# Degree counting on GpSimd split into two bf16 half-arrays with separate update chains, and the fold and clearing code that follows

A Trainium2 kernel in raw Bass, reviewed for correctness before it was run.

## The reference

~~~python
import numpy as np
import jax
import jax.numpy as jnp
def _softmax(x, axis=-1):
    return jax.nn.softmax(x, axis=axis)
def _gelu(x):
    return jax.nn.gelu(x, approximate=True)
def _silu(x):
    return jax.nn.silu(x)
def _sigmoid(x):
    return jax.nn.sigmoid(x)
def _layernorm(x, axis=-1, eps=1e-05):
    m = jnp.mean(x, axis=axis, keepdims=True)
    v = jnp.var(x, axis=axis, keepdims=True)
    return (x - m) / jnp.sqrt(v + eps)
def _scatter_add(tgt, idx, src, axis=0):
    return tgt.at[idx].add(src)
def _segment_sum(src, seg, n):
    return jax.ops.segment_sum(src, seg, n)
kernel_name = 'mk_gnn_resnorm_d2_gnn_r16_531f1e'
def setup_inputs(seed: int=0):
    np.random.seed(seed)
    _w = jnp.asarray
    def _rec_inputs():
        import jax
        import jax.numpy as jnp
        _gk = jax.random.key(seed)
        x = -0.000202 + 1 * jax.random.normal(jax.random.fold_in(_gk, 1), (6250, 64), jnp.float32)
        src = jax.random.randint(jax.random.fold_in(_gk, 2), (200000,), 0, 6250, jnp.int32)
        dst = jax.random.randint(jax.random.fold_in(_gk, 3), (200000,), 0, 6250, jnp.int32)
        _o = jnp.argsort(dst, stable=True)
        src = src[_o]
        dst = dst[_o]
        edge_attr3_2x64 = jax.random.uniform(jax.random.fold_in(_gk, 12), (200000, 2, 64), jnp.float32, 0.0, 1)
        return (x, src, dst, edge_attr3_2x64)
    x, src, dst, edge_attr3_2x64 = _rec_inputs()
    def _L0_gnn_setup():
        import jax, jax.numpy as jnp
        import numpy as np
        BETA = 0.2
        GAMMA = 0.95
        N_NODES = 6250
        N_EDGES = 100000
        D = 64
        key = jax.random.key(seed)
        k1, k2, k3, k4 = jax.random.split(key, 4)
        z = jax.random.normal(k1, (N_NODES, D), dtype=jnp.float32)
        e = jax.random.uniform(k2, (N_EDGES, 2, D), dtype=jnp.float32)
        src = jax.random.randint(k3, (N_EDGES,), 0, N_NODES, dtype=jnp.int64)
        dst = jax.random.randint(k4, (N_EDGES,), 0, N_NODES, dtype=jnp.int64)
        return {'z': z, 'e': e, 'src': src, 'dst': dst}
    _L0_gnn_all = _L0_gnn_setup()
    _L0_gnn_in = {k: v for k, v in _L0_gnn_all.items() if k in ()}
    del _L0_gnn_all
    def _L1_gnn_setup():
        import jax, jax.numpy as jnp
        import numpy as np
        N_NODES = 3125
        N_EDGES = 25000
        FEAT = 64
        HEADS = 4
        key = jax.random.key(seed)
        k = jax.random.split(key, 7)
        x = jax.random.normal(k[0], (N_NODES, FEAT), dtype=jnp.float32)
        edge_index = jax.random.randint(k[1], (2, N_EDGES), 0, N_NODES, dtype=jnp.int32)
        s = 1.0 / np.sqrt(FEAT)
        Wq = jax.random.normal(k[2], (HEADS, FEAT, FEAT), dtype=jnp.float32) * s
        Wk = jax.random.normal(k[3], (HEADS, FEAT, FEAT), dtype=jnp.float32) * s
        Wv = jax.random.normal(k[4], (HEADS, FEAT, FEAT), dtype=jnp.float32) * s
        Wout = jax.random.normal(k[5], (FEAT, FEAT), dtype=jnp.float32) * s
        return {'x': x, 'Wq': Wq, 'Wk': Wk, 'Wv': Wv, 'Wout': Wout, 'edge_index': edge_index}
    _L1_gnn_all = _L1_gnn_setup()
    _L1_gnn_in = {k: v for k, v in _L1_gnn_all.items() if k in ('Wq', 'Wk', 'Wv', 'Wout')}
    del _L1_gnn_all
    return {'x': x, 'src': src, 'dst': dst, 'edge_attr3_2x64': edge_attr3_2x64, 'L1_gnn_Wq': _L1_gnn_in['Wq'], 'L1_gnn_Wk': _L1_gnn_in['Wk'], 'L1_gnn_Wv': _L1_gnn_in['Wv'], 'L1_gnn_Wout': _L1_gnn_in['Wout']}
def reference(x, src, dst, edge_attr3_2x64, L1_gnn_Wq, L1_gnn_Wk, L1_gnn_Wv, L1_gnn_Wout):
    import jax
    import jax.numpy as jnp
    def _L0_gnn_ref(z, e, src, dst):
        import jax, jax.numpy as jnp
        import numpy as np
        BETA = 0.2
        GAMMA = 0.95
        N_NODES = 6250
        N_EDGES = 100000
        D = 64
        n = z.shape[0]
        zmax = jnp.max(z, axis=-1, keepdims=True)
        e0 = e[:, 0, :]
        e1 = e[:, 1, :]
        q = GAMMA * zmax[src] * e1 + e0
        sum_q = jax.ops.segment_sum(q, dst, num_segments=n)
        sum_ac = jax.ops.segment_sum(e1, dst, num_segments=n)
        z_new = BETA * z + (1.0 - BETA) * sum_q / (sum_ac + 1e-06)
        deg = jax.ops.segment_sum(jnp.ones(dst.shape, dtype=z.dtype), dst, num_segments=n)
        return jnp.where(deg[:, None] > 0, z_new, z)
    def _L1_gnn_ref(x, Wq, Wk, Wv, Wout, edge_index):
        import jax, jax.numpy as jnp
        import numpy as np
        N_NODES = 3125
        N_EDGES = 25000
        FEAT = 64
        HEADS = 4
        sender, receiver = (edge_index[0], edge_index[1])
        n = x.shape[0]
        scale = x.shape[1] ** (-0.5)
        Q = jnp.einsum('nf,hfd->hnd', x, Wq)
        K = jnp.einsum('nf,hfd->hnd', x, Wk)
        V = jnp.einsum('nf,hfd->hnd', x, Wv)
        s = jnp.einsum('hef,hef->eh', Q[:, receiver], K[:, sender]) * scale
        m = jax.ops.segment_max(s, receiver, num_segments=n)
        p = jnp.exp(s - m[receiver])
        denom = jax.ops.segment_sum(p, receiver, num_segments=n)
        alpha = p / denom[receiver]
        msg = alpha.T[:, :, None] * V[:, sender]
        agg = jax.vmap(lambda mh: jax.ops.segment_sum(mh, receiver, num_segments=n))(msg)
        out = jnp.nan_to_num(agg.mean(axis=0))
        return x + out @ Wout
    edge_index = jnp.stack([src, dst])
    x = _layernorm(x + _L0_gnn_ref(x, edge_attr3_2x64, src, dst), axis=-1)
    x = _layernorm(x + _L1_gnn_ref(x, L1_gnn_Wq, L1_gnn_Wk, L1_gnn_Wv, L1_gnn_Wout, edge_index), axis=-1)
    return x
_drawn_inputs = setup_inputs
def setup_inputs(seed=0):
    import zlib
    import numpy as np
    out = dict(_drawn_inputs(seed))
    spreads = {}
    factors = {}
    for name, (base, spread) in spreads.items():
        noise = np.random.default_rng([zlib.crc32(name.encode()), seed]).standard_normal(out[name].shape)
        drawn = base * np.exp(spread * noise) if base else spread * noise
        out[name] = jnp.asarray(drawn.astype(out[name].dtype))
    for name, factor in factors.items():
        out[name] = (out[name] * factor).astype(out[name].dtype)
    return out
~~~

## The kernel before

This version passed the check below.

Parts that the change does not touch are left out, as marked.

~~~python
from contextlib import ExitStack
import numpy as np
import concourse.bass as bass
from concourse import mybir
ALU = mybir.AluOpType
ACT = mybir.ActivationFunctionType
F32 = mybir.dt.float32
BF16 = mybir.dt.bfloat16
I32 = mybir.dt.int32
AX_X = mybir.AxisListType.X
P = 128
CPP = 4
CH = P * CPP
BETA, GAMMA = 0.2, 0.95
MASKED = -1.0e30
NO_MAX = 1.0e25
FMAX = 3.4028234663852886e38
def gnn_resnorm_kernel(nc, x, src, dst, edge, Wq, Wk, Wv, Wout, out):
    N, D = x.shape
    E = src.shape[0]
    H = Wq.shape[0]
    NB = -(-N // P)
    NPAD = NB * P
    GN = P // H // 2
    NG = NPAD // GN
    NW = NG // 2
    WPB = P // (2 * GN)
    HP = P // 2
    D2 = 2 * D
    EW = D2 + 1
    FULL = E // CH
    SJ = 2 * CPP
    SC = P * SJ
    NS = -(-E // SC)
    TAIL = (E - (NS - 1) * SC) // CPP
    S1 = 7
    UN = 28
    HEAD = UN
    RQ = 7
    W = 24
    QT = 32
    LANES = NB
    S2 = 8
    SB = 3
# ... lines 45 to 47 left out
    NCH = FULL + 1
    NC = -(-NCH // S2) * S2
    NBL = NC // S2
    EPAD = NC * CH
    TP_ = NC // CPP
    assert NS % UN == 0 and UN % S1 == 0 and UN % HB4 == 0 and NS % 2 == 0 and HEAD > 3 and HB4 * SJ * 2 * W + CH <= S2 * CPP * D and SJ * NB + 4 * W <= CH and UN % (4 * RQ) == 0 and 0 < TAIL <= P and (E - (NS - 1) * SC) % CPP == 0 and NC % CPP == 0
    assert NS * SC == EPAD and 2 * TP_ == NS and (NCH - H2) % U2 == 0 and NBL > SB and E - FULL * CH > 0 and (E - FULL * CH) % CPP == 0 and 2 * W <= D and TP_ % 16 == 2 and NS % 4 == 0
    UG = -(-NB // 4)
    assert NB % 4 == 1
    LAST = N - (NB - 1) * P
    ctx = ExitStack()
    with ctx:
        def sb(name, shape, dt=F32):
            return ctx.enter_context(nc.sbuf_tensor(name, shape, dt))
        def pb(name):
            return ctx.enter_context(nc.psum_tensor(name, [P, 512], F32))
        def sem(name):
            return ctx.enter_context(nc.semaphore(name))
        dst_turned = nc.dram_tensor("dst_turned", [EPAD], F32, kind="Internal").ap()
        codes_dram = nc.dram_tensor("codes_dram", [3, EPAD + 4 * SC], BF16, kind="Internal").ap()
        x1_dram = nc.dram_tensor("x1_dram", [NPAD, D], F32, kind="Internal").ap()
        visits_dram = nc.dram_tensor("visits_dram", [7 * NC], I32, kind="Internal").ap()
        big = sb("big", [P, (NW + 1) * P])
        AN = NPAD + 2 * W
        ta = (NW + 1) * P - 2 * AN
        acc = big[:, ta:ta + 2 * AN].rearrange("p (q n) -> p q n", q=2)
        t0 = 0
        e_sb = [big[:, t0 + k * SC:t0 + (k + 1) * SC].rearrange("p (h c e) -> p h c e", h=2, c=CPP) for k in range(S1)]
        RE = CPP * CH
# ... lines 77 to 84 left out
        U = big[0:D, :]
        assert t1 + 2 * RE <= ta and 3 * RE <= S1 * SC and NB * D <= 2 * RE
        x1 = sb("x1", [P, NB * D])
        x1v = x1[:, :].rearrange("p (b d) -> p b d", d=D)
        tmpv = tmp[:, :].rearrange("p (b d) -> p b d", d=D)
        stat = sb("stat", [P, 4 * NB])
        ident = sb("ident", [P, P])
        lohi = sb("lohi", [TP_, 4 * CPP])
        lohi_i = sb("lohi_i", [TP_, 12 * CPP], I32)
        wide = sb("wide", [TP_, 2 * CPP])
        wide_i = sb("wide_i", [TP_, 2 * CPP], I32)
        visits = sb("visits", [1, 7 * NC + 4], I32)
        words = sb("words", [TP_, 4 * CPP], I32)
        wv = sb("wv", [P, H, D])
        wo = sb("wo", [P, D])
        A = sb("A", [P, H, D])
        present_w = sb("present_w", [P, NB])
        eps = sb("eps", [P, 1])
        O = sb("O", [P, (NW + 1) * D])
        l_st = sb("l_st", [P, NW + 1])
        nm_st = sb("nm_st", [P, NW + 1])
        present = O[:, 0:AN]
        o1 = AN
        rel_all = O[:, o1:o1 + (NS + 2) * SJ].rearrange("p (s j) -> p s j", j=SJ)
        rel = rel_all[:, 0:NS, :]
        o2 = o1 + (NS + 2) * SJ
        o3 = o2 + (NS + 2) * SJ // 2
        hi_col = O[:, o2:o3].bitcast(BF16).rearrange("p (s j) -> p s j", j=SJ)
        rows = [O[:, o3 + k * CH:o3 + (k + 1) * CH].bitcast(BF16) for k in range(RQ)]
        assert o3 + RQ * CH <= (NW + 1) * D
        HB = RE // 2
        row_a, row_b, sq_a, row_q = (O[0:TP_, k * HB:(k + 1) * HB].bitcast(BF16) for k in range(4))
        dst_raw = O[0:TP_, 4 * HB:4 * HB + RE].bitcast(I32)
        assert 4 * HB + RE <= AN
        XS = sb("XS", [P, S2 * CPP * D])
        hi_i = XS[0:TP_, 0:RE].bitcast(I32)
        hz = [XS[:, k * SJ * 2 * W:(k + 1) * SJ * 2 * W].rearrange("p (j w) -> p j w", j=SJ) for k in range(HB4)]
        dst_bs = sb("dst_bs", [P, 4 * CH], I32)
        dst_b = [big[D:96, k * S2 * CH:(k + 1) * S2 * CH] for k in range(SB)]
        idx2 = [dst_bs[:, 3 * CH + k * S2 * CPP:3 * CH + (k + 1) * S2 * CPP] for k in range(SB)]
        assert SB * S2 * CH <= ta and SB * S2 * CPP <= CH
        dst_perm = big[0:TP_, t1 + RE:t1 + 2 * RE]
        XT = [sb(f"XT{k}", [96, CH]) for k in range(2)] + [dst_bs[0:96, 0:CH].bitcast(F32)]
        wq, wk, wqT, wkT = (XT[k][0:D, a:a + H * D].rearrange("f (h d) -> f h d", h=H) for k in range(2) for a in (0, H * D))
# ... lines 129 to 134 left out
        PTX = PmX
# ... lines 136 to 144 left out
        nm_old = sb("nm_old", [P, 2])
        alpha = sb("alpha", [P, 2])
        rsum = sb("rsum", [P, 2])
        near = [t.bitcast(BF16) for t in (dst_bs[:, 0:CH], dst_bs[:, CH:2 * CH], XS[:, S2 * CPP * D - CH:S2 * CPP * D], dst_bs[:, 3 * CH:4 * CH])]
        picked = PmPT[:, :].rearrange("p (s e) -> p s e", s=2)[:, :, 0:SJ * LANES]
        HH = SJ * LANES // 2
        hi_hot = [t.bitcast(BF16) for t in (PmX[:, 0:2 * HH], big[:, t1 + 2 * RE:t1 + 2 * RE + 2 * HH])]
        assert t1 + 2 * RE + 2 * HH <= ta
        table3 = sb("table3", [P, 3, LANES], BF16)
        code_w = sb("code_w", [P, P], BF16)
        code_t = big[:, t1 + RE:t1 + RE + P]
        code_c = sb("code_c", [P, 4])
        code_i = sb("code_i", [P, 3], I32)
        lane_ids = dst_bs[:, 2 * CH:2 * CH + HH].bitcast(BF16)
        win_rel = sb("win_rel", [P, W])
        zm = [sb(f"zm{k}", [P, 2 * SJ]) for k in range(2)]
        hzp = [XS[:, k * SJ * 4 * W:(k + 1) * SJ * 4 * W].rearrange("p (j w) -> p j w", w=2 * W) for k in range(2)]
        relX = sb("relX", [P, SJ])
        part2 = dst_bs[:, 2 * CH + HH:2 * CH + HH + 8 * W].bitcast(F32)
        part1 = dst_bs[:, 2 * CH + HH + 8 * W:2 * CH + HH + 12 * W].bitcast(F32)
        assert HH + 12 * W <= CH
        ones = sb("ones", [P, 1])
        TB = 4
        GW = 4 * D
        TG = -(-NB // TB)
        TW = TB * D
        sum_e = [XS[:, k * GW:(k + 1) * GW] for k in range(2)]
        ratio = [XS[:, (2 + k) * GW:(3 + k) * GW] for k in range(3)]
        sum_q = [XS[:, (5 + k) * GW:(6 + k) * GW] for k in range(3)]
        sq1 = [Pm[:, k * GW:(k + 1) * GW] for k in range(2)]
        xt1 = [PT[:, k * GW:(k + 1) * GW] for k in range(2)]
        OT = [XS[:, k * 2 * CH:(k + 1) * 2 * CH] for k in range(2)]
        agg = [Pm[:, k * TW:(k + 1) * TW] for k in range(2)]
        aggT = [PT[:, k * TW:(k + 1) * TW] for k in range(2)]
        eqm = PmX[:, 0:TW].bitcast(mybir.dt.uint32)
        sqr = [big[:, k * TW:(k + 1) * TW] for k in range(2)]
        psA, psS, psS1, psT = (pb(n) for n in ("psA", "psS", "psS1", "psT"))
        psVX = ctx.enter_context(nc.psum_tensor("psVX", [P, 1024], F32))
        psV, psX = psVX[:, 0:512], psVX[:, 512:1024]
        psM, psN = (pb(n) for n in ("psM", "psN"))
        zpair = psVX[:, :].rearrange("p (s e) -> p s e", s=2)[:, :, 0:SJ * LANES]
        psSc = (psS, psS1)
        psVc = (psV, psM)
# ... lines 188 to 194 left out
        turn_banks = (psA, psS1, psV, psM)
        fold_a, fold_b = (psA, psS1), (psS, psT)
        u_turn, u_banks = (psX, psN), ((psV, psM), (psS1, psT))
        s_dstt, s_dsts, s_x, s_w, s_dall, s_sall, s_vst, s_vld, s_codes, s_coded = (
# ... lines 199 to 206 left out
        lr1 = [sem(f"rows_loaded{k}") for k in range(RQ)]
        (b_done, oh_done, z_done, hi_done, sel_done, zm_done, hot_done, hz_done, seg_done, add_done, deg_read, deg_done,
         deg_t, summed, half_added) = (
            sem(n) for n in ("distances_done", "near_done", "lanes_done", "hi_hot_done", "picked_done", "zm_done", "hot_done",
                             "hz_done", "seg_done", "add_done", "deg_read", "deg_done", "deg_part", "deg_summed", "half_added"))
        s_max, s_pass, s_passd, s_passp, s_moved = (sem(n) for n in ("passes_known", "pass_over", "pass_summed", "pass_counted", "span_moved"))
        s_all1, s_fold, s_zero = (sem(n) for n in ("sums_complete", "folded", "state_zeroed"))
        g_e, g_q, g_ratio, g_prod, g_diff, g_mid, g_sq, g_var, g_dev, g_inv = (
# ... lines 215 to 261 left out
        def _(sp):
            LR = E - (TP_ - 1) * RE
            TM = TP_ // 16 * 16
# ... lines 265 to 294 left out
            sp.wait_ge(s_vst, 65)
            sp.dma_start(visits[0:1, 0:7 * NC], visits_dram.rearrange("(a n) -> a n", a=1)).then_inc(s_vld, 32)
            def load_rows(g, slot):
                for q in range(4):
                    sp.dma_start(rows[slot][q * QT:q * QT + 3, :].rearrange("r (u e) -> r u e", u=2),
                                 codes_dram[:, bass.ds(g * 4 * SC, 4 * SC)].rearrange("r (u q e) -> r u q e", u=2, q=4)[:, :, q, :]).then_inc(lr1[slot], 16)
            def load_edges(t, slot):
                if isinstance(t, int) and t == NS - 1:
                    sp.dma_start(e_sb[slot][0:TAIL, 0, :, :], tail_v).then_inc(ld1[slot], 16)
                else:
                    sp.dma_start(e_sb[slot][:, :, :, :], edge_v[bass.ds(t, 1)].rearrange("s p h c d -> (s p) h c d")).then_inc(ld1[slot], 16)
            over, segs, pairs = (sp.alloc_register(n) for n in ("pass_over", "seg_base", "pair_base"))
            sp.reg_mov(over, 1)
            sp.reg_mov(segs, 0)
            sp.reg_mov(pairs, 0)
            def load_step(t, k, i):
                seg0, pair0 = sp.snap(segs, min_val=0), sp.snap(pairs, min_val=0)
                if not (isinstance(t, int) and t < S1):
                    sp.wait_ge(seg_done, seg0 + (t - S1 + 4))
                load_edges(t, k % S1)
                g = (k + 11) // 4
# ... lines 316 to 321 left out
            sp.wait_ge(s_max, 1)
            with sp.Fori(0, sp.value_load(visits[0:1, 7 * NC:7 * NC + 1], min_val=1, max_val=300)):
                now = sp.snap(over, min_val=1)
                sp.reg_add(over, over, 1)
                sp.wait_ge(s_pass, now)
                for g in range(3):
                    load_rows(g, g % RQ)
                for t in range(HEAD):
                    load_step(t, t, None)
                if NS > 2 * UN:
                    with nc.Fori(0, (NS - 2 * UN) // UN, engines=(sp.engine,), hint_back_edge=True) as i:
                        for k in range(UN):
                            load_step(i * UN + (HEAD + k), HEAD + k, i)
# ... lines 335 to 368 left out
        def _(pool):
# ... lines 370 to 374 left out
            pool.iota(lane_ids, [[0, SJ], [1, LANES]], base=0, channel_multiplier=0,
                      allow_small_or_imprecise_dtypes=True)
            pool.iota(win_rel[:, :], [[1, W]], base=0, channel_multiplier=0,
                      allow_small_or_imprecise_dtypes=True)
            pool.iota(code_i[:, 0:1], [[0, 1]], base=0, channel_multiplier=1).then_inc(s_const, 1)
            pool.wait_ge(s_const, 3)
            pool.iota(win_ids[D:96, :], [[GN, NG]], base=0, channel_multiplier=0,
                      allow_small_or_imprecise_dtypes=True).then_inc(s_const, 1)
            pool.wait_ge(s_const, 4)
            pool.iota(row_j[D:96, :], [[0, 2]], base=0, channel_multiplier=1,
                      allow_small_or_imprecise_dtypes=True).then_inc(s_const, 1)
            pool.wait_ge(s_const, 5)
            for t in Ubuf:
# ... lines 388 to 394 left out
            last.then_inc(s_const, 1)
            pool.wait_ge(s_const, 7)
            pool.memset(acc, 0.0).then_inc(s_acc0, 1)
            pool.memset(ones[:, :], 1.0)
            pool.wait_ge(s_coded, 144)
            pool.wait_ge(s_rel, 1)
            pool.memset(present, 0.0).then_inc(s_pres0, 1)
            lo_p = [pool.alloc_register(f"low{q}") for q in range(4)]
            pcc = pool.alloc_register("superchunk")
            ppc = pool.alloc_register("pair")
            pool.reg_mov(ppc, 1)
            over = pool.alloc_register("pass_over")
            pool.reg_mov(pcc, 1)
            pool.reg_mov(over, 1)
            def present_pair(t, k):
                buf = hzp[k // 2 % 2]
                hot4 = buf.rearrange("p (h j) w -> p h j w", h=4)
                h2 = part2.rearrange("p (h j w) -> p h j w", h=4, j=2)
                h1 = part1.rearrange("p (h w) -> p h w", h=4)
                vv, pp = pool.snap(pcc, min_val=1), pool.snap(ppc, min_val=1)
                nxt = pool.snap(vv + 1, min_val=1)
                pool.load(lo_p, visits[0:1, bass.ds(t * 2, 4)])
                spans = [present[:, bass.ds(pool.snap(r, min_val=0, max_val=AN - W), W)] for r in lo_p]
                pool.wait_ge(hot_done, pp)
                pool.wait_ge(zm_done, pp)
                pool.tensor_tensor(buf[:, :, W:2 * W], buf[:, :, 0:W], zm[k // 2 % 2][:, :].unsqueeze(2).broadcast_to([P, 2 * SJ, W]), ALU.mult).then_inc(hz_done, 1)
                pool.tensor_tensor(h2, hot4[:, :, 0:2, 0:W], hot4[:, :, 2:4, 0:W], ALU.add).then_inc(deg_read, 1)
                pool.wait_ge(deg_read, pp + 1)
                pool.wait_ge(deg_done, vv)
                pool.tensor_tensor(h1, h2[:, :, 0, :], h2[:, :, 1, :], ALU.add).then_inc(summed, 1)
                pool.wait_ge(summed, pp)
                pool.tensor_tensor(spans[0], spans[0], h1[:, 0, :], ALU.add).then_inc(deg_t, 1)
                pool.wait_ge(deg_t, vv)
                pool.tensor_tensor(spans[1], spans[1], h1[:, 1, :], ALU.add).then_inc(deg_done, 1)
                pool.wait_ge(deg_done, nxt)
                pool.tensor_tensor(spans[2], spans[2], h1[:, 2, :], ALU.add).then_inc(deg_t, 1)
                pool.wait_ge(deg_t, nxt)
                pool.tensor_tensor(spans[3], spans[3], h1[:, 3, :], ALU.add).then_inc(deg_done, 1)
                pool.reg_add(pcc, pcc, 2)
                pool.reg_add(ppc, ppc, 1)
            pool.wait_ge(s_init, 2)
            pool.wait_ge(s_max, 1)
            with pool.Fori(0, pool.value_load(visits[0:1, 7 * NC:7 * NC + 1], min_val=1, max_val=300)):
                now = pool.snap(over, min_val=1)
                pool.wait_ge(s_pass, now)
                pool.reg_add(over, over, 1)
                for t in range(0, HEAD, 2):
                    present_pair(t, t)
                if NS > HEAD:
                    with nc.Fori(0, (NS - HEAD) // UN, engines=(pool.engine,), hint_back_edge=True) as i:
                        for k in range(0, UN, 2):
                            present_pair(i * UN + (HEAD + k), HEAD + k)
                counted = pool.snap(pcc, min_val=1)
                pool.wait_ge(deg_done, counted)
                pool.sem_inc(s_passp, 1)
            pool.sem_inc(s_all1, 1)
            pool.wait_ge(s_all1, 2)
            pool.memset(O[:, NPAD:(NW + 1) * D], 0.0)
            def towards(g):
                b0, nb = wide_of(g)
                n = nb * D
                r, x_ = ratio[g % 3][:, 0:n], x1[:, b0 * D:b0 * D + n]
                pool.wait_ge(g_q, g + 1)
                last = pool.memset(O[:, b0 * P:(b0 + nb) * P], 0.0)
                if g == UG - 1:
                    last.then_inc(s_zero, 1)
                pool.tensor_tensor(r, r, sum_q[g % 3][:, 0:n], ALU.mult).then_inc(g_prod, 1)
                pool.wait_ge(g_prod, g + 1)
                pool.tensor_tensor(r, r, x_, ALU.subtract).then_inc(g_diff, 1)
                pool.wait_ge(g_diff, g + 1)
                r3 = r.rearrange("p (b d) -> p b d", d=D)
                pool.tensor_tensor(r3, r3, present_w[:, b0:b0 + nb].unsqueeze(2).broadcast_to([P, nb, D]), ALU.mult).then_inc(g_ratio, 1)
            def normalise(g):
                b0, nb = wide_of(g)
                x_ = x1v[:, b0:b0 + nb, :]
                pool.wait_ge(g_inv, g + 1)
                pool.tensor_tensor(x_, x_, stat[:, 3 * NB + b0:3 * NB + b0 + nb].unsqueeze(2).broadcast_to([P, nb, D]), ALU.mult).then_inc(s_x1, 1)
            for g in range(UG + 4):
                if 0 <= g - 4:
                    normalise(g - 4)
                if g < UG:
                    towards(g)
            pool.wait_ge(s_x1d, 16 * UG)
            for c in range(NCH):
                b, k = c // S2, c % S2
# ... lines 480 to 483 left out
                for j in range(CPP):
                    if j == CPP // 2 and c >= S2:
                        pool.wait_ge(s_done, c - S2 + 6)
                    pool.indirect_dma_start(xs(k, j), None, x1_dram,
                                            bass.IndirectOffsetOnAxis(ap=idx2[b % SB][:, k * CPP + j:k * CPP + j + 1], axis=0)).then_inc(xg[k], 16)
            for g in range(TG):
                if g == 0:
                    pool.wait_ge(s_on, 1)
                if g > 1:
                    pool.wait_ge(s_y, g - 1)
                pool.memset(aggT[g % 2], 0.0).then_inc(s_zero_agg, 1)
        @block.vector
        def _(dve):
            links = [0]
            def link(ins):
                links[0] += 1
                ins.then_inc(dch, 1)
                dve.wait_ge(dch, links[0])
            dve.memset(src_raw[(TP_ - 1) // 32 * 32:TP_, :], 0)
            dve.memset(dst_raw[(TP_ - 1) // 32 * 32:TP_, :], -1)
            dve.memset(code_c[:, 0:1], 1.0)
            link(dve.memset(x1v[:, NB - 1, :], 0.0))
            dve.sem_inc(s_init, 1)
            dve.sem_inc(s_x, 16)
            for s, n in ((z_done, 4), (sel_done, 1), (hz_done, 1), (half_added, 3), (add_done, 4), (seg_done, 3), (deg_read, 1), (deg_done, 1), (s_pass, 1)):
                dve.sem_inc(s, n)
            for ps in psG:
                dve.memset(ps[:, :], 0.0)
            dve.sem_inc(s_init, 1)
            def split(t, h=2):
                return t.rearrange("r (h p j) -> r h j p", h=2 * h, j=CPP)
            def lanes_first(t, h=2):
                return t.rearrange("r (h j p) -> r h j p", h=2 * h, j=CPP)
            dve.wait_ge(s_sall, 48)
            link(dve.tensor_scalar(lo_a, src_raw, 4, 7, ALU.logical_shift_right, ALU.bitwise_and))
            link(dve.tensor_scalar(lo_b, src_raw, 15, None, ALU.bitwise_and))
            link(dve.tensor_scalar(lanes_first(row_a), split(lo_a), -4.0, None, ALU.add))
            dve.sem_inc(s_codes, 1)
            link(dve.tensor_scalar(hi_i, src_raw, 7, None, ALU.logical_shift_right))
            dve.sem_inc(s_hii, 1)
            link(dve.tensor_scalar(lanes_first(row_b), split(lo_b), -8.0, None, ALU.add))
            dve.sem_inc(s_codes, 1)
            link(dve.tensor_tensor(sq_a, row_a, row_a, ALU.mult))
            link(dve.tensor_tensor(row_q, row_b, row_b, ALU.mult))
            link(dve.tensor_tensor(row_q, row_q, sq_a, ALU.add))
            dve.sem_inc(s_codes, 1)
            dve.wait_ge(s_dall, 48)
            link(dve.tensor_copy(dst_all, dst_raw))
            link(dve.tensor_scalar(dst_low, dst_all, 0.0, float(NPAD), ALU.is_lt, ALU.mult))
            link(dve.tensor_tensor(dst_low, dst_low, dst_all, ALU.add))
            c4 = CPP
# ... lines 535 to 557 left out
            link(dve.tensor_tensor(col(7), col(3), col(6), ALU.subtract))
            for f, k in enumerate((7, 6, 3, 11)):
                last = dve.tensor_copy(words[:, :].rearrange("p (k f) -> p k f", f=4)[:, :, f], col(k))
            link(last)
# ... lines 562 to 601 left out
            def add_sums(lo, ps, h):
                o = acc[:, :, bass.ds(lo, W)]
                return dve.tensor_tensor(o, o, ps[:, h * 2 * W:(h + 1) * 2 * W].rearrange("p (q w) -> p q w", q=2), ALU.add)
            def hots(t, q):
                r = rel_all[:, bass.ds(t, 2), :].rearrange("p s j -> p (s j)")
                dve.tensor_tensor(hzp[q][:, :, 0:W], win_rel[:, :].unsqueeze(1).broadcast_to([P, 2 * SJ, W]),
                                  r.unsqueeze(2).broadcast_to([P, 2 * SJ, W]), ALU.is_equal).then_inc(hot_done, 1)
            def hi_hots(t, q):
                hi = hi_col[:, bass.ds(t, 2), :].rearrange("p s j -> p (s j)")
                dve.tensor_tensor(hi_hot[q].rearrange("p (j w) -> p j w", w=LANES), lane_ids[:, 0:LANES].unsqueeze(1).broadcast_to([P, 2 * SJ, LANES]),
                                  hi.unsqueeze(2).broadcast_to([P, 2 * SJ, LANES]), ALU.is_equal).then_inc(hi_done, 1)
            def low(q, n):
                return dve.snap(lo_d[q][n], min_val=0, max_val=AN - W)
            def sums_pair(t, k):
                first = isinstance(t, int) and t < 2
# ... lines 617 to 620 left out
                if not first:
                    dve.load(lo_d[q], visits[0:1, bass.ds(t * 2 - 4, 4)])
                dve.wait_ge(z_done, vv + 5)
                dve.wait_ge(hi_done, pp)
                dve.tensor_tensor(picked, zpair, hi_hot[q].rearrange("p (s e) -> p s e", s=2), ALU.mult).then_inc(sel_done, 1)
                if not second:
                    dve.wait_ge(half_added, vv)
                    add_sums(low(1 - q, 3), psG[1], 1).then_inc(add_done, 1)
                dve.wait_ge(sel_done, pp + 1)
                dve.tensor_reduce(zm[q][:, :].rearrange("p (s j) -> p s j", s=2), picked.rearrange("p s (j w) -> p s j w", w=LANES), AX_X, ALU.add).then_inc(zm_done, 1)
                if not first:
                    dve.wait_ge(seg_done, v1)
                    dve.wait_ge(add_done, v1)
                    add_sums(low(q, 0), psG[0], 0).then_inc(half_added, 1)
                hi_hots(t + 2, 1 - q)
                if not first:
                    dve.wait_ge(half_added, v1)
                    add_sums(low(q, 1), psG[0], 1).then_inc(add_done, 1)
                dve.wait_ge(seg_done, v2)
                dve.wait_ge(deg_read, pp)
                hots(t + 2, 1 - q)
                if not first:
                    dve.wait_ge(add_done, v2)
                    add_sums(low(q, 2), psG[1], 0).then_inc(half_added, 1)
                dve.reg_add(tc, tc, 2)
                dve.reg_add(pc, pc, 1)
            def last_sums():
                v = [dve.snap(tc, min_val=1)]
                v += [dve.snap(v[0] + n, min_val=1) for n in (1, 2, 3)]
                dve.load(lo_d[0], visits[0:1, 2 * NS - 4:2 * NS])
                dve.wait_ge(half_added, v[0])
                add_sums(low(1, 3), psG[1], 1).then_inc(add_done, 1)
                for n in range(2):
                    dve.wait_ge(seg_done, v[n + 1])
                    dve.wait_ge(add_done, v[n + 1])
                    add_sums(low(0, 2 * n), psG[n], 0).then_inc(half_added, 1)
                    dve.wait_ge(half_added, v[n + 1])
                    add_sums(low(0, 2 * n + 1), psG[n], 1).then_inc(add_done, 1)
                dve.wait_ge(add_done, v[3])
            dve.wait_ge(s_vld, 32)
            fewest = visits[0:1, 7 * NC:7 * NC + 1]
            link(dve.tensor_reduce(fewest, visits[0:1, 6 * NC:7 * NC], AX_X, ALU.max))
            link(dve.tensor_scalar(fewest, fewest, 1.0, None, ALU.add))
# ... lines 664 to 695 left out
            def take_sums(g):
# ... lines 697 to 700 left out
                dve.tensor_tensor(sum_q[g % 3][:, 0:n].rearrange("p (b d) -> p b d", d=D),
                                  fold_a[g % 2][:, 0:nb * P].rearrange("p (b e) -> p b e", e=P)[:, :, 0:D],
                                  sum_q[g % 3][:, 0:n].rearrange("p (b d) -> p b d", d=D), ALU.add)
                dve.tensor_scalar(present_w[:, b0:b0 + nb], fold_b[g % 2][:, GW:GW + nb], 0.5, 1.0 - BETA, ALU.is_gt, ALU.mult).then_inc(g_q, 1)
            def centre_first(g):
                b0, nb = wide_of(g)
# ... lines 707 to 739 left out
            HALVES = (slice(0, HP), slice(HP, P))
# ... lines 741 to 898 left out
        def _(act):
# ... lines 900 to 921 left out
            def near_step(k):
                vv = act.snap(ac, min_val=1)
                if k % 2 == 0:
                    pair = act.snap(bc, min_val=1)
                    act.wait_ge(b_done, pair)
                    act.reg_add(bc, bc, 1)
                act.wait_ge(z_done, vv)
                for h in range(2):
                    last = act.activation(near[k % 4][:, h * CH:(h + 1) * CH], psD[k % 2][h][:, :], ACT.Relu,
# ... lines 931 to 990 left out
            def take_U(t, cols, s):
                even, odd = cols
                act.copy(t[0:D, 0:HP], U[:, bass.ds(even * P, HP)])
                act.copy(t[0:D, HP:P], U[:, bass.ds(odd * P + HP, HP)]).then_inc(s, 1)
            def take_rows(t, b):
                tv = t[0:D, :].rearrange("f (j i p) -> f i j p", j=CPP // 2, i=2)
# ... lines 997 to 1044 left out
            for m in range(H2):
                attend(m, m)
            with nc.Fori(0, (NCH - H2) // U2, engines=(act.engine,), hint_back_edge=True) as i:
                for k in range(U2):
                    attend(i * U2 + (H2 + k), H2 + k)
# ... lines 1050 to 1077 left out
        def _(pe):
# ... lines 1079 to 1085 left out
            for h in range(H):
                last = pe.matmul(psX[0:D, h * D:(h + 1) * D], wqT[:, h, :], wkT[:, h, :], start=True, stop=True)
            last.then_inc(s_A, 1)
            def turn_columns(rows_, done):
                v = rows_.rearrange("r (h p j) -> r h j p", h=4, j=CPP)
                for b, ps in enumerate(turn_banks):
                    for j in range(4):
                        last = pe.transpose(ps[:, j * TP_:(j + 1) * TP_], v[:, b, j, :], ident[0:TP_, 0:TP_])
# ... lines 1094 to 1113 left out
            def distances(slot, part):
                for q in range(4):
                    r = slice(q * QT, q * QT + 3)
                    last = pe.matmul(psD[q // 2][q % 2][:, :], code_w[r, :], rows[slot][r, part * CH:(part + 1) * CH], start=True, stop=True)
                last.then_inc(b_done, 1)
            def lanes(k):
                for j in range(SJ):
                    for c in range(3):
                        last = pe.matmul(psZ[k % 2][:, j * LANES:(j + 1) * LANES], near[k % 4][:, j * P:(j + 1) * P], table3[:, c, :],
                                         start=(c == 0), stop=(c == 2))
                last.then_inc(z_done, 1)
            def sums_of(slot, buf, ps, done):
                for j in range(SJ):
# ... lines 1127 to 1132 left out
            def sums_step(k, vv, pp):
                loaded = pe.snap(edges_r, min_val=16)
                pe.wait_ge(hz_done, pp)
                pe.wait_ge(add_done, vv)
                pe.wait_ge(ld1[k % S1], loaded)
                sums_of(k % S1, hz[k % HB4], psG[k % 2], seg_done)
                if k % S1 == S1 - 1:
                    pe.reg_add(edges_r, edges_r, 16)
# ... lines 1141 to 1149 left out
            def pair(t, k):
# ... lines 1151 to 1155 left out
                distances(u // 2 % RQ, u % 2)
                pe.wait_ge(sel_done, pp)
                lanes(k)
                lanes(k + 1)
# ... lines 1160 to 1167 left out
            pe.wait_ge(s_tab, 1)
            pe.wait_ge(s_max, 1)
            with pe.Fori(0, pe.value_load(visits[0:1, 7 * NC:7 * NC + 1], min_val=1, max_val=300)):
                rows_of(0)
                distances(0, 0)
                for t in range(0, HEAD, 2):
                    pair(t, t)
                if NS > HEAD:
                    with nc.Fori(0, (NS - HEAD) // UN, engines=(pe.engine,), hint_back_edge=True) as i:
                        for k in range(0, UN, 2):
                            pair(i * UN + (HEAD + k), HEAD + k)
                sums_pair(NS - 2, pe.snap(pc, min_val=1), pe.snap(ppc, min_val=1))
            pe.wait_ge(s_all1, 2)
            for g in range(UG):
                b0, nb = wide_of(g)
                if g > 1:
                    pe.wait_ge(g_q, g - 1)
                for b in range(nb):
                    n0 = (b0 + b) * P
                    pe.transpose(fold_a[g % 2][:, b * P:(b + 1) * P], acc[:, 0, n0:n0 + P], ident[:, :])
                    pe.matmul(fold_b[g % 2][:, b * D:(b + 1) * D], acc[:, 1, n0:n0 + P], ident[:, D:D2], start=True, stop=True)
                    last = pe.matmul(fold_b[g % 2][:, GW + b:GW + b + 1], present[:, n0:n0 + P], ones[:, :], start=True, stop=True)
                last.then_inc(s_fold, 1)
            def turn_nodes(u):
                b0, nb = wide_of(u)
                pe.wait_ge(s_x1, u + 1)
                if u > 1:
                    pe.wait_ge(s_xTc, u - 1)
                for j in range(-(-nb // 2)):
                    w = min(2, nb - 2 * j) * D
                    last = pe.transpose(u_turn[u % 2][0:w, j * P:(j + 1) * P], x1[:, (b0 + 2 * j) * D:(b0 + 2 * j) * D + w], ident[:, :])
                last.then_inc(s_xT, 1)
            def through_A(u):
                nb = wide_of(u)[1]
                pe.wait_ge(s_xTc, u + 1)
                if u == 1:
                    pe.wait_ge(g_q, UG)
                if u > 1:
                    pe.wait_ge(s_uc, u - 1)
                    pe.wait_ge(s_ud, u - 1)
                for hp in range(2):
                    for i in range(min(2, nb)):
                        n = -(-nb // 2) * P
                        r = slice(i * D, (i + 1) * D)
                        last = pe.matmul(u_banks[u % 2][i][:, hp * 2 * P:hp * 2 * P + n], A[r, 2 * hp:2 * hp + 2, :].rearrange("f h d -> f (h d)"),
                                         xt1[u % 2][r, 0:n], start=True, stop=True)
                last.then_inc(s_up, 1)
            pe.wait_ge(s_Ac, 1)
# ... lines 1216 to 1223 left out
            xv = pe.alloc_register("further_visit")
            visits_r = [pe.alloc_register(f"visits{q}") for q in range(8)]
            pe.reg_mov(cc, H2 + 1)
            pe.reg_mov(xv, 1)
# ... lines 1228 to 1240 left out
            def further_visits(J):
                with pe.If_ne(visits_r[J % 8], 1):
                    with pe.Fori(1, pe.snap(visits_r[J % 8], min_val=2, max_val=NW)):
                        xx = pe.snap(xv, min_val=1)
                        pe.wait_ge(x_mask, xx)
                        pe.wait_ge(x_u, xx)
                        pe.matmul(psA[:, :], Ubuf[2][:, :], XT[J % 3][:, :], start=True, stop=True).then_inc(x_s, 1)
                        pe.wait_ge(x_exp, xx)
                        pe.sem_inc(turn_steps, 1)
# ... lines 1250 to 1253 left out
            def attend(m, J, i):
# ... lines 1255 to 1258 left out
                if on(0) and J % 4 == 0:
                    pe.load(visits_r[J % 8:J % 8 + 4], visits[0:1, bass.ds(m + 5 * NC, 4)])
                if on(0):
                    pe.wait_ge(xg[J % S2], 16 * CPP * (J // S2 + 1) + (0 if i is None else i * (16 * CPP * U2 // S2)))
# ... lines 1263 to 1271 left out
                if on(1):
                    pe.wait_ge(mask_done, vv)
                    pe.wait_ge(u_done, vv)
                    pe.matmul(psSc[1 - a][:, :], Ubuf[1 - a][:, :], XT[(J - 1) % 3][:, :], start=True, stop=True).then_inc(s_done, 1)
                if not isinstance(m, int):
                    pe.reg_add(cc, cc, 1)
            for m in range(H2):
                attend(m, m, None)
            with nc.Fori(0, (NCH - H2) // U2, engines=(pe.engine,), hint_back_edge=True) as i:
                for k in range(U2):
                    attend(i * U2 + (H2 + k), H2 + k, i)
# ... lines 1283 to 1306 left out
            def through_out(g):
# ... lines 1308 to 1310 left out
                for b in range(blocks(g)):
                    for r in (slice(0, D), slice(D, P)):
                        last = pe.matmul(psY[g % 2][r, b * D:(b + 1) * D], aggT[g % 2][r, b * D:(b + 1) * D], wo[r, :], start=True, stop=True)
                last.then_inc(s_y, 1)
            turn_O(0)
# ... lines 1316 to 1322 left out
_INS = ["x", "src", "dst", "edge_attr3_2x64", "L1_gnn_Wq", "L1_gnn_Wk", "L1_gnn_Wv", "L1_gnn_Wout"]
def kernel(**inputs):
# ... lines 1325 to 1328 left out
    for name in _INS:
        a = np.ascontiguousarray(inputs[name])
        arrays[f"in_{name}"] = a
        args.append(nc.dram_tensor(f"in_{name}", a.shape, mybir.dt.from_np(a.dtype), kind="ExternalInput").ap())
    out = nc.dram_tensor("out", inputs["x"].shape, F32, kind="ExternalOutput").ap()
# ... lines 1334 to 1337 left out
~~~

## The change

The per-node presence counts were one fp32 array, so the four window additions of each pair of superchunks formed one serial chain on GpSimd. The change keeps the same bytes but views them as two bf16 arrays. Even windows add into the first under `deg_t`, odd windows into the second under `deg_done`, so two short chains replace one long one. The partial sum moves earlier and the register load later, to fill the waits. The fold adds both halves in PSUM with two bf16 matmuls, and the clearing of `O` follows the new layout.

~~~diff
--- before.py
+++ after.py
@@ -103,8 +103,9 @@
         O = sb("O", [P, (NW + 1) * D])
         l_st = sb("l_st", [P, NW + 1])
         nm_st = sb("nm_st", [P, NW + 1])
         present = O[:, 0:AN]
+        present_h = [present.bitcast(BF16)[:, h * AN:(h + 1) * AN] for h in range(2)]
         o1 = AN
         rel_all = O[:, o1:o1 + (NS + 2) * SJ].rearrange("p (s j) -> p s j", j=SJ)
         rel = rel_all[:, 0:NS, :]
         o2 = o1 + (NS + 2) * SJ
@@ -162,9 +163,9 @@
         relX = sb("relX", [P, SJ])
         part2 = dst_bs[:, 2 * CH + HH:2 * CH + HH + 8 * W].bitcast(F32)
         part1 = dst_bs[:, 2 * CH + HH + 8 * W:2 * CH + HH + 12 * W].bitcast(F32)
         assert HH + 12 * W <= CH
-        ones = sb("ones", [P, 1])
+        ones = sb("ones", [P, 1], BF16)
         TB = 4
         GW = 4 * D
         TG = -(-NB // TB)
         TW = TB * D
@@ -412,24 +413,24 @@
                 h2 = part2.rearrange("p (h j w) -> p h j w", h=4, j=2)
                 h1 = part1.rearrange("p (h w) -> p h w", h=4)
                 vv, pp = pool.snap(pcc, min_val=1), pool.snap(ppc, min_val=1)
                 nxt = pool.snap(vv + 1, min_val=1)
-                pool.load(lo_p, visits[0:1, bass.ds(t * 2, 4)])
-                spans = [present[:, bass.ds(pool.snap(r, min_val=0, max_val=AN - W), W)] for r in lo_p]
                 pool.wait_ge(hot_done, pp)
                 pool.wait_ge(zm_done, pp)
                 pool.tensor_tensor(buf[:, :, W:2 * W], buf[:, :, 0:W], zm[k // 2 % 2][:, :].unsqueeze(2).broadcast_to([P, 2 * SJ, W]), ALU.mult).then_inc(hz_done, 1)
                 pool.tensor_tensor(h2, hot4[:, :, 0:2, 0:W], hot4[:, :, 2:4, 0:W], ALU.add).then_inc(deg_read, 1)
+                pool.load(lo_p, visits[0:1, bass.ds(t * 2, 4)])
+                spans = [present_h[n % 2][:, bass.ds(pool.snap(r, min_val=0, max_val=AN - W), W)] for n, r in enumerate(lo_p)]
                 pool.wait_ge(deg_read, pp + 1)
+                pool.tensor_tensor(h1, h2[:, :, 0, :], h2[:, :, 1, :], ALU.add).then_inc(summed, 1)
+                pool.wait_ge(deg_t, vv)
                 pool.wait_ge(deg_done, vv)
-                pool.tensor_tensor(h1, h2[:, :, 0, :], h2[:, :, 1, :], ALU.add).then_inc(summed, 1)
                 pool.wait_ge(summed, pp)
                 pool.tensor_tensor(spans[0], spans[0], h1[:, 0, :], ALU.add).then_inc(deg_t, 1)
-                pool.wait_ge(deg_t, vv)
                 pool.tensor_tensor(spans[1], spans[1], h1[:, 1, :], ALU.add).then_inc(deg_done, 1)
+                pool.wait_ge(deg_t, nxt)
+                pool.tensor_tensor(spans[2], spans[2], h1[:, 2, :], ALU.add).then_inc(deg_t, 1)
                 pool.wait_ge(deg_done, nxt)
-                pool.tensor_tensor(spans[2], spans[2], h1[:, 2, :], ALU.add).then_inc(deg_t, 1)
-                pool.wait_ge(deg_t, nxt)
                 pool.tensor_tensor(spans[3], spans[3], h1[:, 3, :], ALU.add).then_inc(deg_done, 1)
                 pool.reg_add(pcc, pcc, 2)
                 pool.reg_add(ppc, ppc, 1)
             pool.wait_ge(s_init, 2)
@@ -444,19 +445,22 @@
                     with nc.Fori(0, (NS - HEAD) // UN, engines=(pool.engine,), hint_back_edge=True) as i:
                         for k in range(0, UN, 2):
                             present_pair(i * UN + (HEAD + k), HEAD + k)
                 counted = pool.snap(pcc, min_val=1)
+                pool.wait_ge(deg_t, counted)
                 pool.wait_ge(deg_done, counted)
                 pool.sem_inc(s_passp, 1)
             pool.sem_inc(s_all1, 1)
             pool.wait_ge(s_all1, 2)
-            pool.memset(O[:, NPAD:(NW + 1) * D], 0.0)
+            pool.memset(O[:, NPAD // 2:AN // 2], 0.0)
+            pool.memset(O[:, AN // 2 + NPAD // 2:(NW + 1) * D], 0.0)
             def towards(g):
                 b0, nb = wide_of(g)
                 n = nb * D
                 r, x_ = ratio[g % 3][:, 0:n], x1[:, b0 * D:b0 * D + n]
                 pool.wait_ge(g_q, g + 1)
-                last = pool.memset(O[:, b0 * P:(b0 + nb) * P], 0.0)
+                for o in (0, AN // 2):
+                    last = pool.memset(O[:, o + b0 * HP:o + (b0 + nb) * HP], 0.0)
                 if g == UG - 1:
                     last.then_inc(s_zero, 1)
                 pool.tensor_tensor(r, r, sum_q[g % 3][:, 0:n], ALU.mult).then_inc(g_prod, 1)
                 pool.wait_ge(g_prod, g + 1)
@@ -504,9 +508,9 @@
             dve.memset(code_c[:, 0:1], 1.0)
             link(dve.memset(x1v[:, NB - 1, :], 0.0))
             dve.sem_inc(s_init, 1)
             dve.sem_inc(s_x, 16)
-            for s, n in ((z_done, 4), (sel_done, 1), (hz_done, 1), (half_added, 3), (add_done, 4), (seg_done, 3), (deg_read, 1), (deg_done, 1), (s_pass, 1)):
+            for s, n in ((z_done, 4), (sel_done, 1), (hz_done, 1), (half_added, 3), (add_done, 4), (seg_done, 3), (deg_read, 1), (deg_t, 1), (deg_done, 1), (s_pass, 1)):
                 dve.sem_inc(s, n)
             for ps in psG:
                 dve.memset(ps[:, :], 0.0)
             dve.sem_inc(s_init, 1)
@@ -1185,9 +1189,10 @@
                 for b in range(nb):
                     n0 = (b0 + b) * P
                     pe.transpose(fold_a[g % 2][:, b * P:(b + 1) * P], acc[:, 0, n0:n0 + P], ident[:, :])
                     pe.matmul(fold_b[g % 2][:, b * D:(b + 1) * D], acc[:, 1, n0:n0 + P], ident[:, D:D2], start=True, stop=True)
-                    last = pe.matmul(fold_b[g % 2][:, GW + b:GW + b + 1], present[:, n0:n0 + P], ones[:, :], start=True, stop=True)
+                    for h in range(2):
+                        last = pe.matmul(fold_b[g % 2][:, GW + b:GW + b + 1], present_h[h][:, n0:n0 + P], ones[:, :], start=(h == 0), stop=(h == 1))
                 last.then_inc(s_fold, 1)
             def turn_nodes(u):
                 b0, nb = wide_of(u)
                 pe.wait_ge(s_x1, u + 1)
~~~

## The check

The check is the build for the chip, then a run in the instruction-level simulator with its race detector on. The run must end, and the outputs must be finite and agree with the reference within bounds. The ways it can end:

A. it passes
B. a data race: two accesses to the same memory (SBUF, PSUM or DRAM) that nothing orders, a PSUM bank conflict among them
C. a semaphore race: a wait that different increments can meet, or an increment or clear that is not ordered with a wait and can change what the wait sees
D. deadlock or hang: instructions wait on each other for ever, whether the build finds the cycle, the simulator stops, or the run times out
E. NaN or inf turns up in an output or on the way
F. wrong values: finite, but they differ from the reference by more than the check allows
G. a read of memory that was never written or still holds another tile's data, or an access out of bounds
H. the build refuses the kernel: no space, an operand or instruction that the hardware rules do not allow, or a check of the builder such as low-precision accumulation
I. the chip stops the program with an error

## The review, before the run

Sizes: NB = 49, NPAD = 6272, W = 24, AN = 6320, NS = 196, UG = 13. `O` is [128, 12608] fp32.

**Layout.** `present.bitcast(BF16)` has 12640 columns. In fp32 columns of `O`, half 0 is 0:3160 and half 1 is 3160:6320. The window start is bounded by `max_val=AN - W`, so a span ends by 6320 and stays inside its half. The halves meet on a 4-byte boundary, so spans 0 and 1 never share a byte. An odd bf16 start is legal: the Trainium skill ("SBUF — State Buffer") asks only for element alignment.

**Counts on `deg_t` and `deg_done`.**
- Both now start at 1 from the vector engine's `sem_inc` list. The second `s_init` increment follows that list, and GpSimd waits `s_init` ≥ 2 before its loop.
- Trip 1 has vv = 1 and nxt = 2. Span 0 raises `deg_t` to 2, span 2 waits for 2 and raises it to 3, the next trip's vv.
- Spans 1 and 3 do the same on `deg_done`.
- A pass has 98 trips, so `pcc` rises by 196 and both semaphores equal `counted` at its end. Both are waited on before `s_passp`.
- Only ordered GpSimd additions raise either one after the start, so no two unordered increments can meet one wait.

**`h1` overwritten earlier: least trusted.** The write of `h1` used to follow `wait_ge(deg_done, vv)`, which covered the previous trip's reads. It now precedes both chain waits. What remains is `pool.wait_ge(deg_read, pp + 1)`. That increment comes from this trip's `h2` addition, issued after the previous trip's spans 2 and 3 on the same in-order queue, so meeting it implies they have finished. The old kernel relied on such completion order: the iotas of `lane_ids` and `win_rel` are signalled only by the later `code_i` iota. Each element stays in its own partition, so the cores do not cross.

**Other scratch.** `h2` is rewritten only after the previous trip's `wait_ge(summed, pp)`. `h1` is read only after that same wait in its own trip. The vector engine's refill of `hzp` still depends on `deg_read`, whose count is unchanged.

**Register load.** `lo_p` is reloaded after the previous spans were issued, still inside the pass and after `s_pass`. The table cannot change under it, because `s_passp` follows.

**Fold.** For each block the two matmuls write the same column `GW + b`, with `start=(h == 0)` on the first and nothing between them. The Trainium skill ("PSUM — Partial Sum Buffer") says the start clears the written-bits of the bank but not its data. Earlier columns therefore keep their finished values, and the second matmul accumulates. Both operands are bf16 and the output is fp32. `s_fold` rides on the last matmul. The counts reach PE through `s_all1`, after both end-of-pass waits.

**Clearing.**
- The tails are 3136:3160 and 6296:12608. PE reads 0:3136 and 3160:6296, so nothing overlaps.
- `towards(g)` clears `b0 * HP` to `(b0 + nb) * HP` in each half. These are the columns group g read, and `g_q` gates the clear.
- Thirteen groups plus the tails cover every column. `s_zero` is on the second memset of the last group, after all others in order.

**Dtypes and initialisation.** The fp32 `memset(present, 0.0)` zeroes both bf16 views. Adding fp32 `h1` into bf16 is a mixed-dtype addition. The vector engine already mixes fp32 `zpair` with bf16 `hi_hot`, and adds bf16 in place with `row_q`. No shown line proves the mix on GpSimd, which leaves a small build risk. `table3` occupies 294 bytes and is followed by a bf16 and then an fp32 tensor, so a two-byte `ones` should not disturb allocation. Another use of `ones` in omitted lines cannot be excluded.

**Numerics.** A partition's count for one node is a small integer, exact in bf16 up to 256. The only consumer tests `is_gt` 0.5, so even rounding could not flip it.

A 0.91, B 0.03, C 0.01, D 0.01, E 0.005, F 0.01, G 0.005, H 0.02, I 0.00

Forecast: A

## The result

The version passed the check. It also gave the right result on a Trainium2 chip.

## An earlier try

An earlier version of this change failed with a data race:

~~~text
RaceCondition: Single-core race (core 0)
WRITE(O) without proper synchronization with prior op READ(O) which is PE instruction #8300, but this WRITE is only synchronized with PE instructions through #8297.
Prior Instruction I-29347 :  PE Matmult out=[dt.float32@psT_set+256:[[512, 128], [1, 1]]] in=[dt.bfloat16@ones_set:[[1, 128], [1, 1]], dt.bfloat16@O_set+512:[[25216, 128], [1, 128]]] start_tensor_calc=True stop_tensor_calc=False tile_size=(128, 128) tile_position=(0, 0) 
Current Instruction I-3139 :  PL Memset wait:S[group_q_kept]>=1 out=[dt.float32@O_set:[[12608, 128], [1, 512]]] mode=Const constant=0 
  Fil
~~~

From that version to this one:

~~~diff
--- before.py
+++ after.py
@@ -445,25 +445,27 @@
                     with nc.Fori(0, (NS - HEAD) // UN, engines=(pool.engine,), hint_back_edge=True) as i:
                         for k in range(0, UN, 2):
                             present_pair(i * UN + (HEAD + k), HEAD + k)
                 counted = pool.snap(pcc, min_val=1)
                 pool.wait_ge(deg_t, counted)
                 pool.wait_ge(deg_done, counted)
                 pool.sem_inc(s_passp, 1)
             pool.sem_inc(s_all1, 1)
             pool.wait_ge(s_all1, 2)
-            pool.memset(O[:, NPAD:(NW + 1) * D], 0.0)
+            pool.memset(O[:, NPAD // 2:AN // 2], 0.0)
+            pool.memset(O[:, AN // 2 + NPAD // 2:(NW + 1) * D], 0.0)
             def towards(g):
                 b0, nb = wide_of(g)
                 n = nb * D
                 r, x_ = ratio[g % 3][:, 0:n], x1[:, b0 * D:b0 * D + n]
                 pool.wait_ge(g_q, g + 1)
-                last = pool.memset(O[:, b0 * P:(b0 + nb) * P], 0.0)
+                for o in (0, AN // 2):
+                    last = pool.memset(O[:, o + b0 * HP:o + (b0 + nb) * HP], 0.0)
                 if g == UG - 1:
                     last.then_inc(s_zero, 1)
                 pool.tensor_tensor(r, r, sum_q[g % 3][:, 0:n], ALU.mult).then_inc(g_prod, 1)
                 pool.wait_ge(g_prod, g + 1)
                 pool.tensor_tensor(r, r, x_, ALU.subtract).then_inc(g_diff, 1)
                 pool.wait_ge(g_diff, g + 1)
                 r3 = r.rearrange("p (b d) -> p b d", d=D)
                 pool.tensor_tensor(r3, r3, present_w[:, b0:b0 + nb].unsqueeze(2).broadcast_to([P, nb, D]), ALU.mult).then_inc(g_ratio, 1)
             def normalise(g):
~~~

## Which parts matter

Each of these was run through the same check:

- the change without its part at lines 448 to 452 (from `pool.wait_ge(deg_done, counted)`) of the kernel before: passed the check
- the change without its part at lines 508 to 1189 (from `for s, n in ((z_done, 4), (sel_done, 1), (hz_done, 1), (half_added, 3)`) of the kernel before: was refused by the build ("AssertionError: matmul: lhsT has dtype dt.float32 and rhs dt.bfloat16; when either input is float32 or float32r both must have the same dtype (the compiler back end fails NEFF generation with NCC_IBIR034 "Mixing of 32-bit and non-32-bit Matmult inputs not supported"); tensor_copy one operand into a tile of the other's dtype /   line 1338, in kernel: gnn_resnorm_kernel(nc, *args, out) /   line 1081, in gnn_resnorm_kernel: @block.tensor")

## Why

**Clearing `O`.** This is the place the earlier try decides. Its group clear was `O[:, b0 * P:(b0 + nb) * P]`, fp32 columns, while PE now reads bf16 columns. The failing write has 512 fp32 columns from 0 and waits for `S[group_q_kept]>=1`, so it is `towards(0)`. It covers bf16 columns 0:1024 of half 0, which are the counts of groups 0 and 1. The race names a read of bf16 columns 512:640 into `psT_set+256`. That is the first block of group 1, `fold_b[1]` column `GW`, with `start` true, so half 0. Group 0's `g_q` does not order that read.

The new clear uses `b0 * HP` to `(b0 + nb) * HP` at offsets 0 and `AN // 2`. Group g then clears exactly what group g read: for g = 0, fp32 columns 0:256 and 3160:3416.

**The tails.** PE reads fp32 columns 0:3136 and 3160:6296. The new tails are 3136:3160 and 6296:12608, so they meet none of these. The old tail began at 6272 and overlaps 6272:6296, which is nodes 6224 to 6271 of half 1.

The run without lines 448 to 452 kept that old tail, dropped the `deg_t` wait, and still passed. It differs from the failing try only in the group clear and that wait, so the group clear is what cured the reported race. By arithmetic the old tail still zeroes counts that the last group reads. The evidence does not settle why that passed. Omitted lines may order the memset before the read, and then either no node's `is_gt` 0.5 test flipped or the changed rows stayed within bounds.

**The wait `pool.wait_ge(deg_t, counted)`.** The same run shows that the check does not need it. Span 3 is issued after span 2 on one in-order queue, so `deg_done` at `counted` stands for both, as the simulator appears to treat it. The wait is cheap protection.

**Chains.** `deg_t` and `deg_done` both start at 1. The first trip has vv = 1 and nxt = 2, and the trip leaves both at 3, the next vv. After 98 trips both equal `counted`. Had `(deg_t, 1)` been missing, `pool.wait_ge(deg_t, vv)` would stand before `spans[0]` in the same queue, and `spans[0]` is the next instruction that raises `deg_t`. Trip 1 would wait for ever. The run that left this out also left out the matmul change, and the build refused it first, so the hang itself was not run.

**Fold.** That refusal names an fp32 lhsT against a bf16 rhs, which at this matmul are `present` and `ones`. With a bf16 `ones`, a non-32-bit operand such as `present_h[h]` is therefore required. The two matmuls of a block run back to back, with `start=(h == 0)`. The Trainium skill, "PSUM — Partial Sum Buffer", says a starting matmul clears the written-bits of the whole bank on its quadrants, not the data. Had all h = 0 matmuls come before all h = 1, on the chip the next block's starts would have cleared the bits, and h = 1 would have replaced the count of every block but the group's last. Not run.

**`h1` written earlier.** `pool.wait_ge(deg_read, pp + 1)` is met by this trip's `h2` addition, issued after the previous trip's spans 2 and 3. The race detector accepted this order. Had the write stood before that wait, nothing shown would cover the reads of the previous trip's spans 2 and 3. Not run.

**Numbers.** Small counts are exact in bf16, and the only consumer shown is a test against 0.5. The mixed fp32 and bf16 addition on GpSimd built and gave the right result.

## On a chip

This version was run on a Trainium2 chip and gave the right result, but one result does not cover every timing. The reuse of `h1` rests on each GpSimd core working in order on its own partitions; the Trainium skill, "GPSIMD Engine Reference", warns of stale reads where an instruction reads partitions that a different core wrote in the preceding one, and the code has no such crossing here. No chip result is shown for the variant without lines 448 to 452.

## The review in hindsight

The forecast was right. The deciding step was the clearing paragraph: the review converted both tails and `b0 * HP` to fp32 columns of `O` and set them beside PE's reads 0:3136 and 3160:6296. The earlier try failed in that very conversion.

It was also right that the `deg_read` wait covers the early `h1` write, and that `start=(h == 0)` with adjacent matmuls keeps the earlier columns. Its build risk over adding fp32 `h1` into bf16 did not come true.

One ranking is open to question. It named the `h1` rewrite as least trusted, while the earlier try shows that the byte ranges cleared under the new layout were the sharper hazard. It reasoned that PE gets the counts "after both end-of-pass waits"; the run without one of them passed, so that wait was not what the check depended on.

## What to carry to other kernels

When a buffer keeps its bytes but gets a narrower dtype, convert every later access to it into one unit, above all the clears and tails in code far from the change. A clear that still counts in the old elements reaches too far, here twice as far, and can run into a reader that its semaphore does not cover. When a chain is split over two semaphores, check the start value of each against the first trip's wait. A part whose removal passes the check is not thereby shown to be needless: work out the overlap in numbers as well.
